# Reordered per-trip stages of the pipelined Mamba and mixture-of-experts kernel: router products, token ranking and placing, scan, and the share of expert work per trip

A Trainium2 kernel in Tile, reviewed for correctness before it was run.

## The reference

~~~python
import numpy as np
import jax
import jax.numpy as jnp
def _softmax(x, axis=-1):
    return jax.nn.softmax(x, axis=axis)
def _gelu(x):
    return jax.nn.gelu(x, approximate=True)
def _silu(x):
    return jax.nn.silu(x)
def _sigmoid(x):
    return jax.nn.sigmoid(x)
def _layernorm(x, axis=-1, eps=1e-05):
    m = jnp.mean(x, axis=axis, keepdims=True)
    v = jnp.var(x, axis=axis, keepdims=True)
    return (x - m) / jnp.sqrt(v + eps)
def _scatter_add(tgt, idx, src, axis=0):
    return tgt.at[idx].add(src)
def _segment_sum(src, seg, n):
    return jax.ops.segment_sum(src, seg, n)
kernel_name = 'mk_seq_postln_d1_jaxref_r4_a0e41a'
def setup_inputs(seed: int=0):
    np.random.seed(seed)
    _w = jnp.asarray
    def _L0_attn_setup():
        import jax, jax.numpy as jnp
        import numpy as np
        D_MODEL, D_STATE, D_CONV, EXPAND = (256, 16, 4, 2)
        D_INNER = EXPAND * D_MODEL
        BATCH, SEQ = (2, 1024)
        key = jax.random.key(seed)
        ks = jax.random.split(key, 6)
        s = 0.02
        return {'input_tensor': jax.random.normal(ks[0], (BATCH, SEQ, D_MODEL), jnp.float32), 'W_in': jax.random.normal(ks[1], (D_MODEL, 2 * D_INNER), jnp.float32) * s, 'conv_w': jax.random.normal(ks[2], (D_INNER, 1, D_CONV), jnp.float32) * s, 'conv_b': jnp.zeros((D_INNER,), jnp.float32), 'W_x': jax.random.normal(ks[3], (D_INNER, 2 * D_STATE + 1), jnp.float32) * s, 'A_log': jnp.log(jnp.arange(1, D_STATE + 1, dtype=jnp.float32)), 'D_param': jnp.ones((D_INNER,), jnp.float32), 'W_out': jax.random.normal(ks[4], (D_INNER, D_MODEL), jnp.float32) * s}
    _L0_attn_in = _L0_attn_setup()
    def _L0_ffn_setup():
        import jax, jax.numpy as jnp
        import numpy as np
        D_MODEL, D_FF, N_EXP = (256, 1024, 8)
        key = jax.random.key(seed)
        ks = jax.random.split(key, 8)
        s = lambda fan_in: 1.0 / np.sqrt(fan_in)
        x = jax.random.normal(ks[0], (4, 512, D_MODEL), dtype=jnp.float32)
        Wr = jax.random.uniform(ks[1], (N_EXP, D_MODEL), jnp.float32, -s(D_MODEL), s(D_MODEL))
        br = jax.random.uniform(ks[2], (N_EXP,), jnp.float32, -s(D_MODEL), s(D_MODEL))
        W1 = jax.random.uniform(ks[3], (N_EXP, D_FF, D_MODEL), jnp.float32, -s(D_MODEL), s(D_MODEL))
        b1 = jax.random.uniform(ks[4], (N_EXP, D_FF), jnp.float32, -s(D_MODEL), s(D_MODEL))
        W2 = jax.random.uniform(ks[5], (N_EXP, D_MODEL, D_FF), jnp.float32, -s(D_FF), s(D_FF))
        b2 = jax.random.uniform(ks[6], (N_EXP, D_MODEL), jnp.float32, -s(D_FF), s(D_FF))
        return {'x': x, 'Wr': Wr, 'br': br, 'W1': W1, 'b1': b1, 'W2': W2, 'b2': b2}
    _L0_ffn_in = _L0_ffn_setup()
    _d = {'L0_attn_input_tensor': _L0_attn_in['input_tensor'], 'L0_attn_W_in': _L0_attn_in['W_in'], 'L0_attn_conv_w': _L0_attn_in['conv_w'], 'L0_attn_conv_b': _L0_attn_in['conv_b'], 'L0_attn_W_x': _L0_attn_in['W_x'], 'L0_attn_A_log': _L0_attn_in['A_log'], 'L0_attn_D_param': _L0_attn_in['D_param'], 'L0_attn_W_out': _L0_attn_in['W_out'], 'L0_ffn_Wr': _L0_ffn_in['Wr'], 'L0_ffn_br': _L0_ffn_in['br'], 'L0_ffn_W1': _L0_ffn_in['W1'], 'L0_ffn_b1': _L0_ffn_in['b1'], 'L0_ffn_W2': _L0_ffn_in['W2'], 'L0_ffn_b2': _L0_ffn_in['b2']}
    _x0 = _d['L0_attn_input_tensor']
    _d['L0_attn_input_tensor'] = jax.random.normal(jax.random.fold_in(jax.random.key(seed), 1), (1, 4096, 256), dtype=_x0.dtype)
    del _x0
    return _d
def reference(L0_attn_input_tensor, L0_attn_W_in, L0_attn_conv_w, L0_attn_conv_b, L0_attn_W_x, L0_attn_A_log, L0_attn_D_param, L0_attn_W_out, L0_ffn_Wr, L0_ffn_br, L0_ffn_W1, L0_ffn_b1, L0_ffn_W2, L0_ffn_b2):
    def _L0_attn_ref(input_tensor, W_in, conv_w, conv_b, W_x, A_log, D_param, W_out):
        import jax, jax.numpy as jnp
        import numpy as np
        D_MODEL, D_STATE, D_CONV, EXPAND = (256, 16, 4, 2)
        D_INNER = EXPAND * D_MODEL
        BATCH, SEQ = (2, 1024)
        b, seq, _ = input_tensor.shape
        n = D_STATE
        xz = input_tensor @ W_in
        conv_in, gated = (xz[..., :D_INNER], xz[..., D_INNER:])
        y = jax.lax.conv_general_dilated(conv_in.transpose(0, 2, 1), conv_w, window_strides=(1,), padding=[(D_CONV - 1, 0)], dimension_numbers=('NCH', 'OIH', 'NCH'), feature_group_count=D_INNER) + conv_b[None, :, None]
        convolved = jax.nn.silu(y.transpose(0, 2, 1))
        x_dbl = convolved @ W_x
        delta = jax.nn.softplus(x_dbl[..., :1])
        Bm = x_dbl[..., 1:1 + n]
        Cm = x_dbl[..., 1 + n:]
        A = -jnp.exp(A_log)
        deltaA = jnp.exp(delta * A)
        deltaBx = delta * Bm * convolved[..., :n]
        def step(h, inp):
            dA, dBx, c = inp
            h = dA * h + dBx
            return (h, jnp.sum(h * c, axis=-1))
        h0 = jnp.zeros((b, n), convolved.dtype)
        _, ys = jax.lax.scan(step, h0, (deltaA.transpose(1, 0, 2), deltaBx.transpose(1, 0, 2), Cm.transpose(1, 0, 2)))
        ssm_out = ys.T[:, :, None]
        skip_out = ssm_out + convolved * D_param
        gated_out = skip_out * jax.nn.silu(gated)
        return gated_out @ W_out
    def _L0_ffn_ref(x, Wr, br, W1, b1, W2, b2):
        import jax, jax.numpy as jnp
        import numpy as np
        D_MODEL, D_FF, N_EXP = (256, 1024, 8)
        B, S, D = x.shape
        xf = x.reshape(-1, D)
        logits = xf @ Wr.T + br
        expert_idx = jnp.argmax(logits, axis=-1)
        h = jax.nn.relu(jnp.einsum('td,efd->etf', xf, W1) + b1[:, None, :])
        y = jnp.einsum('etf,edf->etd', h, W2) + b2[:, None, :]
        out = y[expert_idx, jnp.arange(xf.shape[0])]
        return out.reshape(B, S, D)
    x = L0_attn_input_tensor
    x = _layernorm(x + _L0_attn_ref(x, L0_attn_W_in, L0_attn_conv_w, L0_attn_conv_b, L0_attn_W_x, L0_attn_A_log, L0_attn_D_param, L0_attn_W_out), axis=-1)
    x = _layernorm(x + _L0_ffn_ref(x, L0_ffn_Wr, L0_ffn_br, L0_ffn_W1, L0_ffn_b1, L0_ffn_W2, L0_ffn_b2), axis=-1)
    return x
_drawn_inputs = setup_inputs
def setup_inputs(seed=0):
    import zlib
    import numpy as np
    out = dict(_drawn_inputs(seed))
    spreads = {'L0_attn_conv_b': (0.0, 0.354), 'L0_attn_D_param': (1.0, 0.6)}
    factors = {'L0_attn_W_in': 3.15,
     'L0_attn_conv_w': 8.0,
     'L0_attn_W_x': 8.0,
     'L0_attn_A_log': 8.0,
     'L0_attn_W_out': 2.937,
     'L0_ffn_b1': 4.035,
     'L0_ffn_b2': 3.17}
    for name, (base, spread) in spreads.items():
        noise = np.random.default_rng([zlib.crc32(name.encode()), seed]).standard_normal(out[name].shape)
        drawn = base * np.exp(spread * noise) if base else spread * noise
        out[name] = jnp.asarray(drawn.astype(out[name].dtype))
    for name, factor in factors.items():
        out[name] = (out[name] * factor).astype(out[name].dtype)
    return out
~~~

## The kernel before

This version passed the check below.

Parts that the change does not touch are left out, as marked.

~~~python
from contextlib import ExitStack
import concourse.bass as bass
import concourse.tile as tile
from concourse import mybir
from concourse._compat import with_exitstack
from concourse.masks import make_identity
F32 = mybir.dt.float32
I32 = mybir.dt.int32
BF16 = mybir.dt.bfloat16
F16 = mybir.dt.float16
AF = mybir.ActivationFunctionType
ALU = mybir.AluOpType
AX = mybir.AxisListType
PSUM = bass.MemoryType.PSUM
DRAM = bass.MemoryType.DRAM
P = 128
T, D = 4096, 256
DI, NS, KC = 512, 16, 4
NE, FF = 8, 1024
TB = 512
NB = T // TB
JT = TB // P
NT = T // P
DC = D // P
CC = DI // P
FC = FF // P
NSB = (T + NE * (P - 1)) // P
EARLY = {n: -(-(n * TB - NE * (P - 1)) // P) for n in (3, 5, 6)}
SURE = 32
WARM = 12
AHEAD = 2
SLOTS = 3
RUN = -(-(SURE - EARLY[6]) // SLOTS)
ROOM = (8, 8, 8, 48, 48)
EXTRA, LESS, MORE = len(ROOM), min(ROOM), max(ROOM)
LONG = {EARLY[6] + SLOTS * n: n for n in range(EXTRA)}
assert EXTRA <= RUN and sorted(ROOM) == list(ROOM)
SELDOM = SURE - 4
EPS = 1e-5
Q, H = 32, 64
OFF = 2 * NE * T
XW = 2 * NS + 1
O2 = DC * FF
OB = O2 + FC * D
OC = OB + FC
WROW = OC + D
RD, RB, RC = 0, 32, 64
NR = RC + NS
LOG_SERIES = (0.33333338, 0.19999444, 0.14308298, 0.1071537, 0.1214478)
# ... lines 50 to 67 left out
):
    nc = tc.nc
    ctx.enter_context(tc.manual_schedule(engines={mybir.EngineType.PE}))
    const = ctx.enter_context(tc.tile_pool(name="const", bufs=1))
    dram = ctx.enter_context(tc.tile_pool(name="dram", bufs=1, space=DRAM))
    ps = ctx.enter_context(tc.tile_pool(name="ps", bufs=3, space=PSUM))
    a2 = ctx.enter_context(tc.tile_pool(name="a2", bufs=2))
    a3 = ctx.enter_context(tc.tile_pool(name="a3", bufs=3))
    def bank(tag, name, bufs=None):
        return ps.tile([P, 512], F32, tag=tag, name=name, bufs=bufs)
    x1d = dram.tile([T + 1, D], F32, name="x1d")
    st = {}
    def load(i):
        xTb = a2.tile([P, DC, TB], F32, tag="xTb", name=f"xTb{i}")
# ... lines 82 to 84 left out
        xb = a2.tile([P, JT, D + NE], F32, tag="xb", name=f"xb{i}")
# ... lines 86 to 91 left out
    win = const.tile([P, DC, 2 * DI], F32, name="win")
# ... lines 93 to 102 left out
    cw = const.tile([P, CC, KC], F32, name="cw")
    nc.scalar.dma_start(cw, conv_w.rearrange("(c p) k -> p c k", p=P))
    cb = const.tile([P, CC], F32, name="cb")
    nc.scalar.dma_start(cb, conv_b)
    columns(slice(DI, 2 * DI))
    wr = const.tile([P, DC, Q], F32, name="wr")
    nc.vector.memset(wr, 0.0)
    nc.sync.dma_start(wr[:, :, 0:NE], WrT.rearrange("(c p) e -> p c e", p=P))
    wx = const.tile([P, CC, H], F32, name="wx")
    nc.vector.memset(wx, 0.0)
    al = const.tile([NS, 1], F32, name="al")
    dp = const.tile([P, CC], F32, name="dp")
    wout = const.tile([P, CC, D + NE], F32, name="wout")
    brb = const.tile([P, NE], F32, name="brb")
    nega = const.tile([NS, 1], F32, name="nega")
# ... lines 118 to 125 left out
    eps = const.tile([P, 1], F32, name="eps")
    nc.gpsimd.memset(eps, EPS)
    ident = const.tile([P, P], F32, name="ident")
    make_identity(nc, ident)
    ones = const.tile([P, P], F32, name="ones")
# ... lines 131 to 134 left out
    def iota(shape, pattern, base, channel, name, dtype=F32):
        t = const.tile(shape, dtype, name=name)
# ... lines 137 to 143 left out
    LH = NE * T // P // P
# ... lines 145 to 149 left out
    code = const.tile([P, NT], F32, name="code")
# ... lines 151 to 155 left out
    lists = const.tile([P, LH * P], F32, name="lists")
    nc.gpsimd.memset(lists, 0.0)
    oneb = const.tile([P, P], BF16, name="oneb")
    nc.vector.tensor_copy(oneb, ones)
    trib = const.tile([P, P], BF16, name="trib")
    nc.gpsimd.affine_select(
        trib, oneb, pattern=[[1, P]], compare_op=ALU.is_gt, fill=0.0, base=0,
        channel_multiplier=-1,
    )
    sr = const.tile([P, JT, NR], F32, name="sr")
    nc.gpsimd.memset(sr, 0.0)
    parts_ = const.tile([P, TB], F32, name="parts_")
    nc.gpsimd.memset(parts_, 0.0)
    ones8 = const.tile([P, NE], F32, name="ones8")
    nc.gpsimd.memset(ones8, 1.0)
    earlier = const.tile([P, NB + 1, NE], BF16, name="earlier")
# ... lines 172 to 175 left out
    def layernorm(pool, rows, done, name):
        n = rows.shape[0]
        st = pool.tile([P, 6], F32, tag="st", name=f"st{name}")[0:n, :]
        nc.vector.bn_stats(st, rows)
        mv = pool.tile([P, 2], F32, tag="mv", name=f"mv{name}")[0:n, :]
        nc.vector.bn_aggr(mv, st)
        sd = pool.tile([P, 1], F32, tag="sd", name=f"sd{name}")[0:n, :]
# ... lines 183 to 188 left out
    spare = const.tile([1, NSB - SURE], I32, name="spare")
    expertno = iota([P, NE], [[1, NE]], 0, 0, "expertno")
    r1 = ctx.enter_context(tc.tile_pool(name="r1", bufs=1))
    def order(b0, b):
        if b0 == EARLY[6] and b < SURE - b0:
            b = b % SLOTS * RUN + b // SLOTS
        return slice(b, b + 1)
    def table(b0, nb, columns, rows, early):
        def small(tag, shape, dtype=F32):
            return r1.tile([P, *shape], dtype, tag=tag, name=f"{tag}{b0}")
# ... lines 199 to 207 left out
        nc.vector.tensor_scalar(
            up, pn[:, 0:NE], 0.0 if early else float(P - 1), None, ALU.add
        )
        nc.vector.tensor_scalar(up, up, -P, None, ALU.bitwise_and)
        whole = small("whole", [NE])
        nc.vector.tensor_tensor(whole, up, taken, ALU.subtract)
        longer = 0 if early else EXTRA
        if longer:
            def down(tag, rows):
# ... lines 217 to 279 left out
        if not early:
            total = const.tile([1, 1], I32, name="total")
# ... lines 282 to 312 left out
        nc.vector.tensor_scalar(eb, eb, float(P), None, ALU.mult)
        if not early:
            nc.vector.tensor_scalar(
                spare, eb[0:1, SURE - b0 : NSB - b0], float((NE - 1) * P), None, ALU.min
# ... lines 317 to 322 left out
        widx = const.tile([P, nb], I32, name=f"widx{b0}")
# ... lines 324 to 331 left out
        def lookup():
# ... lines 333 to 343 left out
            tidx = const.tile([P, n], I32, name=f"tidx{b0}")
            nc.vector.scalar_tensor_tensor(tidx, codes, float(T), half, ALU.add, ALU.add)
            for b in range(nb):
                index[b0 + b] = rows, tidx[:, order(b0, b)]
            for b, x in LONG.items() if longer else ():
                further[b] = tidx[:, nb + x : nb + x + 1]
        return lookup
    m2 = ctx.enter_context(tc.tile_pool(name="m2", bufs=2))
    m3 = ctx.enter_context(tc.tile_pool(name="m3", bufs=3))
    held_weights = [const.tile([P, WROW], F32, name=f"we{n}") for n in range(SLOTS)]
    woutT = held_weights[-1][:, 0 : DC * DI].rearrange("p (c n) -> p c n", c=DC)
    def router_weights():
# ... lines 356 to 360 left out
        mean = const.tile([P, NE], F32, name="mean")
# ... lines 362 to 374 left out
    def prefetch(b):
        for n in range(b, min(b + AHEAD, SURE - 1) + 1):
            if n in index and n not in xgs:
                xgs[n] = m3.tile([P, D], F32, tag="xg", name=f"xg{n}", bufs=4)
                gather(xgs[n], *index[n])
                if n in LONG:
                    ends_[n] = a2.tile([P, CC, KC - 1 + TB], F32, tag="xc", name=f"long{n}")
                    ends_[n] = ends_[n].rearrange("p c t -> p (c t)")
                    gather(ends_[n][:, 0:D], index[n][0], further[n])
                    xgf[n] = ends_[n][:, 0:D]
            if n in weights and n not in wes:
                wes[n] = held_weights[n % SLOTS]
                nc.gpsimd.indirect_dma_start(
# ... lines 388 to 391 left out
    def more_of(b):
        return ROOM[LONG[b]] if b in LONG else 0
    def tile_of(b):
        return Q if more_of(b) <= Q else H
    def buffer(b):
        if b not in wide_:
            wide_[b] = a3.tile([P, CC, TB], F32, tag="sg", name=f"wide{b}")
            wide_[b] = wide_[b].rearrange("p c t -> p (c t)")
        return wide_[b]
    def seldom_rows():
        if not seldom_in:
            rows = a3.tile([P, CC, TB], F32, tag="cv", name="seldom")
            seldom_in.append(rows.rearrange("p c t -> p (c t)"))
        return seldom_in[0]
    def turn(b):
# ... lines 407 to 417 left out
        else:
            turned[b] = m2.tile([P, DC * P], F32, tag="xgT", name=f"xgT{b}")
# ... lines 420 to 426 left out
    def hidden(b, half):
        we, xgT, w = wes[b], turned[b], P + more_of(b)
        if half == 0:
            if b in LONG:
                hid[b] = buffer(b)[:, 0 : FC * w].rearrange("p (c t) -> p c t", t=w)
            else:
                hid[b] = m2.tile([P, FC, P], F32, tag="hT", name=f"hT{b}")
        hT = hid[b]
        per = 512 // P if b not in LONG else 2
        for first in range(half * FC // 2, (half + 1) * FC // 2, per):
            ph = bank("mm", f"ph{b}_{first}")
# ... lines 438 to 445 left out
            for n in range(per):
                fc = first + n
                bias = we[:, OB + fc : OB + fc + 1]
                if half == 0:
                    nc.scalar.activation(hT[:, fc, :], ph[:, n * w : (n + 1) * w], AF.Relu, bias=bias)
                else:
                    last[b] = nc.vector.tensor_scalar(
                        hT[:, fc, :], ph[:, n * w : (n + 1) * w], bias, 0.0, ALU.add, ALU.max
                    )
    def close(b, half):
# ... lines 456 to 476 left out
        xss[b] = m2.tile([P, D], F32, tag="xs", name=f"xs{b}")
# ... lines 478 to 481 left out
    def finish(b):
        we, py, xs = wes[b], open_[b], xss[b]
        r = m2.tile([P, D], F32, tag="r", name=f"r{b}")
        nc.vector.tensor_tensor(r, py[:, 0:D], xs, ALU.add)
        ys[b] = m2.tile([P, D], F32, tag="y", name=f"y{b}")
        layernorm(m2, r, ys[b], f"m{b}")
        if b in LONG:
# ... lines 489 to 491 left out
            for g in range(0, P, tile_of(b)):
                nc.vector.tensor_tensor(r, openf[b][g : g + m, 0:D], r if g else xs, ALU.add)
            layernorm(m2, r, yf[b], f"f{b}")
    def scatter(b):
        for rows, at in ((ys[b], index[b][1]), *(((yf[b], further[b][0 : more_of(b), :]),) if b in LONG else ())):
            moved = nc.gpsimd.indirect_dma_start(
                out=out, out_offset=bass.IndirectOffsetOnAxis(ap=at, axis=0),
                in_=rows, in_offset=None, bounds_check=T - 1, oob_is_err=False,
            )
            tc.declare_no_dep(moved.ins, group="rows", reason="blocks have no row in common")
            tc.add_to_no_dep_group("rows", moved.ins)
    def seldom():
        with tc.If(held[1] > (SURE - EARLY[6]) * P, preferred_fallthrough_block=False):
            with tc.For_i(0, NSB - SURE) as n:
# ... lines 506 to 513 left out
                one = m2.tile([P, D], F32, tag="y", name="seldom_x")
                nc.sync.dma_start(one, at)
                xgs[b] = one
                turn(b)
                for half in range(2):
                    hidden(b, half)
# ... lines 520 to 522 left out
    def blocks():
        nonlocal current
        for b in range(SURE):
# ... lines 526 to 533 left out
            if 0 < b:
                scatter(b - 1)
            for n in range(b + 2, NSB, 2) if b >= SURE - 2 else ():
                ys[n] = seldom_rows()[:, (n - SURE) * D : (n - SURE + 1) * D]
                scatter(n)
            if b not in turned:
                turn(b)
            hidden(b, 0)
            yield
            hidden(b, 1)
            yield
            if b + 1 in xgs and b + 1 < SURE:
                turn(b + 1)
            close(b, 0)
            yield
            close(b, 1)
            yield
    quarters = blocks()
    def expert(n=1):
        for _ in range(n):
            next(quarters)
# ... lines 555 to 561 left out
    def project(i, c):
        s = st[i]
        xTb = s["xTb"]
        if c == 0:
            if i == 0:
                s["xc"] = a2.tile([P, CC, KC - 1 + TB], F32, tag="xc", name="xc0")
                nc.gpsimd.memset(s["xc"][:, :, 0 : KC - 1], 0.0)
            s["cv"] = a3.tile([P, CC, TB], F32, tag="cv", name=f"cv{i}")
            s["sg"] = a3.tile([P, CC, TB], F32, tag="sg", name=f"sg{i}")
        xc, cv, sg = s["xc"], s["cv"], s["sg"]
        def products(c, at):
            if c not in banks:
                banks[c] = bank("mm", f"pm{i}_{c}")
            for dc in range(DC):
# ... lines 576 to 578 left out
                )
        if i == 0 and c < 2:
            if c == 0:
                for n in range(2):
                    products(n, slice(0, first))
            products(c, slice(first, TB))
        else:
            products(c, slice(0, TB))
        pm = banks.pop(c)
        if c >= CC:
            evicted = nc.scalar.activation(sg[:, c - CC, :], pm, AF.Silu)
        else:
            nc.scalar.copy(xc[:, c, KC - 1 :], pm)
            acc = a3.tile([P, TB], F32, tag="acc", name=f"acc{i}_{c}")
# ... lines 593 to 601 left out
        if c == CC and i + 1 < NB:
            after = st[i + 1]["xc"] = a2.tile(
# ... lines 604 to 606 left out
    def gauge(i):
# ... lines 608 to 615 left out
        s_["pxs"] = a2.tile([P, TB], F32, tag="pxs", name=f"pxs{i}", bufs=1)
        nc.scalar.copy(s_["pxs"], px)
    def gauge_out(i):
# ... lines 619 to 626 left out
        xd = a2.tile([P, JT, XW], F32, tag="xd", name=f"xd{i}", bufs=1)
        parts = a2.tile([P, JT, 2, XW], F32, tag="parts", name=f"parts{i}", bufs=1)
# ... lines 629 to 632 left out
        e = a2.tile([P, JT], F32, tag="e", name=f"e{i}")
# ... lines 634 to 639 left out
        s = a2.tile([P, JT], F32, tag="s", name=f"s{i}")
        nc.vector.tensor_scalar(s, e, 2.0, None, ALU.add)
        nc.vector.reciprocal(s, s)
        nc.vector.tensor_tensor(s, s, e, ALU.mult)
        w = a2.tile([P, JT], F32, tag="w", name=f"w{i}")
        nc.vector.tensor_tensor(w, s, s, ALU.mult)
        q = a2.tile([P, JT], F32, tag="q", name=f"q{i}")
        nc.vector.tensor_scalar(q, w, LOG_SERIES[-1], None, ALU.mult)
        for a in LOG_SERIES[-2::-1]:
            nc.vector.scalar_tensor_tensor(q, q, a, w, ALU.add, ALU.mult)
        nc.vector.scalar_tensor_tensor(q, q, 1.0, s, ALU.add, ALU.mult)
        delta = a2.tile([P, JT], F32, tag="delta", name=f"delta{i}")
        nc.vector.tensor_scalar(delta, x0, 0.0, None, ALU.max)
        nc.vector.scalar_tensor_tensor(
            sr[:, :, RD : RD + NS], by_state(q), 2.0, by_state(delta), ALU.mult, ALU.add
        )
        nc.vector.tensor_tensor(
            sr[:, :, RB : RB + NS], xd[:, :, 1 : 1 + NS], sr[:, :, RD : RD + NS], ALU.mult
        )
    def scan(i):
        s_, cv = st[i], st[i]["cv"]
        hbefore = st[i - 1]["h"] if i else None
        pt = bank("tr", f"pt{i}", 2)
        for j in range(JT):
            nc.tensor.transpose(pt[0:NR, j * P : (j + 1) * P], sr[:, j, :], ident)
        dA = a2.tile([NS, TB], F32, tag="dA", name=f"dA{i}", bufs=1)
        nc.scalar.activation(dA, pt[RD : RD + NS, :], AF.Exp, scale=nega)
        dBx = a2.tile([NS, TB], F32, tag="dBx", name=f"dBx{i}", bufs=1)
        nc.vector.tensor_tensor(dBx, pt[RB : RB + NS, :], cv[0:NS, 0, :], ALU.mult)
        h = a2.tile([NS, TB], F32, tag="h", name=f"h{i}")
        nc.vector.tensor_tensor_scan(
            h, dA, dBx, 0.0 if hbefore is None else hbefore[:, TB - 1 : TB],
            ALU.mult, ALU.add,
        )
        s_["h"] = h
        nc.vector.tensor_tensor(parts_[0:NS, :], pt[RC : RC + NS, :], h, ALU.mult)
        for n in range(2):
            this = slice(n * Q, n * Q + NS)
            nc.vector.tensor_tensor(
                parts_[(n + 1) * Q : (n + 1) * Q + NS, :], parts_[this, :], upper(this),
                ALU.subtract,
            )
    def upper(rows):
        return parts_[rows, :].bitcast(BF16).rearrange("p (t two) -> p t two", two=2)[:, :, 1]
    def gate(i):
        cv, sg = st[i]["cv"], st[i]["sg"]
        py = bank("o", f"py{i}")
        nc.tensor.matmul(py, lhsT=oneb, rhs=upper(slice(0, P)), start=True, stop=True)
        for c in range(CC):
            nc.vector.scalar_tensor_tensor(
                cv[:, c, :], cv[:, c, :], dp[:, c : c + 1], py, ALU.mult, ALU.add
            )
            eng = nc.vector if c == CC - 1 or (c % 2 and i >= NB - 2) else nc.gpsimd
            eng.tensor_tensor(sg[:, c, :], cv[:, c, :], sg[:, c, :], ALU.mult)
    rxs = {}
    def looked(i):
        return woutT if i == "w" else st[i]["xTb"]
    def look(i):
        prx = bank("tr", f"prx{i}", 2)
        n = TB // 2
        for dc in range(DC):
            for h in range(2):
                g = (2 * dc + h) * Q
                nc.tensor.matmul(
                    prx[g : g + Q, 0:n], lhsT=wr[:, dc, :],
                    rhs=looked(i)[:, dc, h * n : (h + 1) * n], start=True, stop=True,
                    tile_position=(0, g),
                )
        rxs[i] = a2.tile([P, n], F32, tag="rx", name=f"rx{i}")
        nc.scalar.copy(rxs[i], prx[:, 0:n])
    def look_out(i):
        pf = bank("tr", f"pf{i}", 2)
        for s in range(2):
            at = slice(s * P, (s + 1) * P)
            nc.tensor.transpose(pf[:, at], rxs[i][:, at], ident)
        pfv = pf[:, 0 : 2 * P].rearrange("p (s c h e) -> p s c h e", s=2, c=DC, h=2)
        rows = wout if i == "w" else st[i]["xb"]
        beside = rows[:, :, D : D + NE].rearrange("p (h s) e -> p h s e", s=2)
        parts = a2.tile([P, 2, DC, 2, NE], F32, tag="rparts", name=f"rparts{i}", bufs=1)
        for s in range(2):
            nc.scalar.copy(parts[:, s], pfv[:, s, :, :, 0:NE])
        turned_parts = parts.rearrange("p s c h e -> p c h s e")
        nc.vector.tensor_tensor(beside, turned_parts[:, 0], turned_parts[:, 1], ALU.add)
    def project_out(i, j):
        s_, sg, xb = st[i], st[i]["sg"], st[i]["xb"]
        po = bank("o", f"po{i}_{j}")
        for c in range(CC):
            nc.tensor.matmul(
                po[:, 0 : D + NE], lhsT=sg[:, c, j * P : (j + 1) * P], rhs=wout[:, c, :],
                start=(c == 0), stop=(c == CC - 1),
            )
        nc.vector.tensor_tensor(xb[:, j, :], po[:, 0 : D + NE], xb[:, j, :], ALU.add)
        if j == 0:
            s_["mv"] = a2.tile([P, JT, 2], F32, tag="mva", name=f"mva{i}")
        sta = a2.tile([P, 6], F32, tag="sta", name=f"sta{i}_{j}")
        nc.vector.bn_stats(sta, xb[:, j, 0:D])
        nc.vector.bn_aggr(s_["mv"][:, j, :], sta)
        if j < JT - 1:
            return
        mv = s_["mv"]
        sd = s_["sd"] = a2.tile([P, JT], F32, tag="sda", name=f"sda{i}")
        nc.scalar.activation(sd, mv[:, :, 1], AF.Sqrt, bias=eps)
        nc.vector.reciprocal(sd, sd)
        nm = a2.tile([P, JT], F32, tag="nma", name=f"nma{i}")
        nc.vector.scalar_tensor_tensor(nm, mv[:, :, 0], -1.0, sd, ALU.mult, ALU.mult)
        x1 = a2.tile([P, JT, D], F32, tag="x1", name=f"x1{i}", bufs=1)
        for j in range(JT):
            nc.scalar.activation(
                x1[:, j, :], xb[:, j, 0:D], AF.Identity,
                scale=sd[:, j : j + 1], bias=nm[:, j : j + 1],
            )
        nc.sync.dma_start(
            x1d[i * TB : (i + 1) * TB, :].rearrange("(j p) d -> p j d", p=P), x1
        )
    def choose(i):
        sd = st[i]["sd"]
        def by_expert(a):
            return a.unsqueeze(2).to_broadcast([P, JT, NE])
        def by_token(a):
            return a.unsqueeze(1).to_broadcast([P, JT, NE])
        lg = a2.tile([P, JT, NE], F32, tag="lg", name=f"lg{i}")
        nc.vector.tensor_tensor(lg, st[i]["xb"][:, :, D : D + NE], by_expert(sd), ALU.mult)
        nc.vector.tensor_tensor(lg, lg, by_token(brb), ALU.add)
        best = a2.tile([P, JT], F32, tag="best", name=f"best{i}")
        nc.vector.tensor_reduce(best, lg, AX.X, ALU.max)
        nc.vector.tensor_tensor(lg, lg, by_expert(best), ALU.is_equal)
        nc.vector.tensor_tensor(lg, lg, by_token(back), ALU.mult)
        nc.vector.tensor_reduce(best, lg, AX.X, ALU.max)
        oh = a2.tile([P, JT, NE], BF16, tag="oh", name=f"oh{i}")
        nc.vector.tensor_tensor(oh, by_token(back), by_expert(best), ALU.is_equal)
        here = a2.tile([P, NE], F32, tag="here", name=f"here{i}")
        nc.vector.tensor_reduce(here, oh.rearrange("p j e -> p e j"), AX.X, ALU.add)
        nc.vector.tensor_tensor(earlier[:, i + 1, :], earlier[:, i, :], here, ALU.add)
        st[i]["oh"], st[i]["best"] = oh, best
    def rank(i):
        oh, best = st[i]["oh"], st[i]["best"]
        pr = bank("tr", f"pr{i}", 2)
        prv = pr[:, 0 : JT * NE]
        nc.tensor.matmul(
            prv, lhsT=trib, rhs=oh.rearrange("p j e -> p (j e)"), start=True, stop=False
        )
        ohr = oh.rearrange("p j e -> p (j e)")
        for n in range(JT - 1, 0, -1):
            nc.tensor.matmul(
                prv[:, n * NE :], lhsT=oneb, rhs=ohr[:, 0 : (JT - n) * NE], start=False, stop=False
            )
        nc.tensor.matmul(
            prv.rearrange("p (j e) -> p j e", e=NE), lhsT=oneb,
            rhs=earlier[:, i, :].unsqueeze(1).to_broadcast([P, JT, NE]), start=False, stop=True,
        )
        rk = a2.tile([P, JT, NE], F32, tag="rk", name=f"rk{i}")
        nc.vector.tensor_tensor(rk, prv.rearrange("p (j e) -> p j e", e=NE), oh, ALU.mult)
        nc.vector.tensor_reduce(best, rk, AX.X, ALU.add)
        at = a2.tile([P, JT], I32, tag="at", name=f"at{i}")
        nc.vector.tensor_copy(at, best)
        col = a2.tile([P, JT], I32, tag="col", name=f"col{i}")
        nc.vector.tensor_scalar(col, at, P - 1, None, ALU.bitwise_and)
        row = a2.tile([P, JT], F32, tag="row", name=f"row{i}")
        nc.vector.tensor_tensor(row, best, col, ALU.subtract)
        rowh = a2.tile([P, JT, LH * P], F16, tag="rowh", name=f"rowh{i}", bufs=1)
        colh = a2.tile([P, JT, P], F16, tag="colh", name=f"colh{i}", bufs=1)
        nc.vector.tensor_tensor(
            colh, lcol.unsqueeze(1).to_broadcast([P, JT, P]),
            col.unsqueeze(2).to_broadcast([P, JT, P]), ALU.is_equal,
        )
        for j in range(JT):
            (nc.vector if i >= NB - 3 else nc.gpsimd).tensor_scalar(
                rowh[:, j, :], lrow, row[:, j : j + 1],
                code[:, i * JT + j : i * JT + j + 1], ALU.is_equal, ALU.mult,
            )
        st[i]["rowh"], st[i]["colh"] = rowh, colh
    def place(i):
        rowh, colh = st[i]["rowh"], st[i]["colh"]
        pz = bank("tr", f"pz{i}", 2)
        for h in range(LH):
            for j in range(JT):
                nc.tensor.matmul(
                    pz[:, h * P : (h + 1) * P], lhsT=rowh[:, j, h * P : (h + 1) * P],
                    rhs=colh[:, j, :], start=(j == 0), stop=(j == JT - 1),
                )
        nc.vector.tensor_tensor(lists, lists, pz[:, 0 : LH * P], ALU.add)
    lookups = {}
    def blocks_of(i):
        done = len(weights)
        if i + 1 in EARLY:
            lookups[i] = table(done, EARLY[i + 1] - done, i + 1, (i + 1) * TB, True)
        elif i == NB - 1:
            lookups[i] = table(done, NSB - done, NB, T + 1, False)
        prefetch(current)
    def tokens_of(i):
        if i in lookups:
            lookups[i]()
            prefetch(current)
    def have(i):
        return 0 <= i < NB
    for k in range(NB):
        if have(k + 1):
            load(k + 1)
        if k == 0:
            load_later()
        a, b, c = k - 1, k - 2, k - 3
        fill = {NB - 2: (0, 0, 0, 0, 0, 0, 2, 2), NB - 1: (1, 1, 2, 1, 1, 1, 1, 1)}.get(k, (0,) * 8)
        project(k, 0)
        if have(c):
            project_out(c, JT - 2)
        expert(fill[0])
        project(k, 1)
        if have(c):
            project_out(c, JT - 1)
            choose(c)
        if have(a):
            load_rows(a)
        if have(a):
            gauge(a)
            look(k)
        if k == 1:
            look("w")
        expert(fill[1])
        project(k, 2)
        if have(b):
            gate(b)
        if k == 0:
            router_weights()
        if have(c - 1):
            tokens_of(c - 1)
        expert(fill[2])
        project(k, 3)
        if have(a):
            gauge_out(a)
        taps(k, CC - 1)
        expert(fill[3])
        project(k, 4)
        if have(c):
            rank(c)
        expert(fill[4])
        project(k, 5)
        if have(c):
            blocks_of(c)
        if k == 0:
            look(k)
        expert(fill[5])
        project(k, 6)
        if k == NB - 2:
            turn(0)
        if have(b):
            project_out(b, 0)
        expert(fill[6])
        project(k, 7)
        if have(b):
            project_out(b, 1)
        if have(c):
            place(c)
        if have(a):
            look_out(a)
        if k == 1:
            look_out("w")
        if have(a):
            scan(a)
        expert(fill[7])
    a, b, c = NB - 1, NB - 2, NB - 3
    project_out(c, JT - 2)
    expert()
    project_out(c, JT - 1)
    choose(c)
    load_rows(a)
    gauge(a)
    expert()
    gate(b)
    expert()
    tokens_of(c - 1)
    gauge_out(a)
    expert(2)
    project_out(b, 0)
    expert()
    rank(c)
    project_out(b, 1)
    expert()
    blocks_of(c)
    project_out(b, 2)
    expert()
    look_out(a)
    scan(a)
    expert()
    project_out(b, 3)
    choose(b)
    expert()
    place(c)
    expert()
    gate(a)
    expert(2)
    tokens_of(c)
    expert(2)
    rank(b)
    project_out(a, 0)
    expert()
    project_out(a, 1)
    expert()
    project_out(a, 2)
    expert()
    place(b)
    project_out(a, 3)
    choose(a)
    expert(4)
    rank(a)
    expert(2)
    blocks_of(a)
    expert(3)
    place(a)
    expert(3)
    tokens_of(a)
    for _ in quarters:
        if current == SELDOM - 3 and len(held) == 1:
            held += nc.values_load_multi_w_load_instructions(
                held[0], min_val=0, max_val=NSB * P, bass_reorder=False
            )[1]
    scatter(SURE - 1)
def kernel(**inputs):
    import concourse.bacc as bacc
    import numpy as np
    from concourse.bass_utils import run_bass_kernel_spmd
    def given(name):
        return np.asarray(inputs[name])
    x = given("L0_attn_input_tensor").reshape(T, D)
    w1 = given("L0_ffn_W1").reshape(NE, FF, DC, P).transpose(0, 3, 2, 1).reshape(NE * P, DC * FF)
    w2 = given("L0_ffn_W2").reshape(NE, D, FC, P).transpose(0, 3, 2, 1).reshape(NE * P, FC * D)
    b1 = given("L0_ffn_b1").reshape(NE, FC, P).transpose(0, 2, 1).reshape(NE * P, FC)
    b2 = np.broadcast_to(given("L0_ffn_b2")[:, None, :], (NE, P, D)).reshape(NE * P, D)
    arrays = {
        "x": x,
        "xT": x.T,
        "W_in": given("L0_attn_W_in"),
        "conv_w": given("L0_attn_conv_w").reshape(DI, KC),
        "conv_b": given("L0_attn_conv_b").reshape(CC, P).T,
        "W_x": given("L0_attn_W_x"),
        "A_log": given("L0_attn_A_log").reshape(NS, 1),
        "D_param": given("L0_attn_D_param").reshape(CC, P).T,
        "W_out": given("L0_attn_W_out"),
        "W_outT": given("L0_attn_W_out").T,
        "WrT": given("L0_ffn_Wr").T,
        "br": given("L0_ffn_br").reshape(1, NE),
        "experts": np.concatenate([w1, w2, b1, b2], axis=1),
    }
    arrays = {f"in_{k}": np.ascontiguousarray(v) for k, v in arrays.items()}
    nc = bacc.Bacc("TRN2", target_bir_lowering=False, num_devices=1)
    args = [
        nc.dram_tensor(k, v.shape, mybir.dt.from_np(v.dtype), kind="ExternalInput").ap()
        for k, v in arrays.items()
    ]
    args.append(nc.dram_tensor("out_0", (T, D), F32, kind="ExternalOutput").ap())
    with tile.TileContext(nc) as tc:
        mamba_moe(tc, *args)
    r = run_bass_kernel_spmd(nc, [arrays], core_ids=[0])
    return r.results[0]["out_0"].reshape(1, T, D)
~~~

## The change

The change spreads the tensor engine's small jobs more evenly between the eight projection chunks of each trip, so that no transpose or ranking product waits for a vector result that has only just been started. Placing a block's tokens moves into the next trip, and ranking and table building move later in the trip. The scan goes ahead of the router's transposes, and the one-time product of the router with the output weights is made and turned inside trip 1. Expert quarters are shifted from trip `NB - 2` to trip `NB - 1` to fit the new order.

~~~diff
--- before.py
+++ after.py
@@ -837,9 +837,10 @@
             load(k + 1)
         if k == 0:
             load_later()
         a, b, c = k - 1, k - 2, k - 3
-        fill = {NB - 2: (0, 0, 0, 0, 0, 0, 2, 2), NB - 1: (1, 1, 2, 1, 1, 1, 1, 1)}.get(k, (0,) * 8)
+        fill = {NB - 2: (0, 0, 0, 0, 0, 0, 0, 2), NB - 1: (2, 1, 2, 1, 1, 1, 1, 1)}.get(k, (0,) * 8)
+        soon = k == NB - 1
         project(k, 0)
         if have(c):
             project_out(c, JT - 2)
         expert(fill[0])
@@ -848,54 +849,59 @@
             project_out(c, JT - 1)
             choose(c)
         if have(a):
             load_rows(a)
-        if have(a):
             gauge(a)
             look(k)
-        if k == 1:
-            look("w")
         expert(fill[1])
         project(k, 2)
         if have(b):
             gate(b)
         if k == 0:
             router_weights()
+        if k == 1:
+            look("w")
         if have(c - 1):
-            tokens_of(c - 1)
+            place(c - 1)
         expert(fill[2])
         project(k, 3)
         if have(a):
             gauge_out(a)
         taps(k, CC - 1)
         expert(fill[3])
         project(k, 4)
-        if have(c):
+        if have(c - 1):
+            tokens_of(c - 1)
+        if k == 1:
+            look_out("w")
+        if have(c) and soon:
             rank(c)
         expert(fill[4])
         project(k, 5)
-        if have(c):
+        if have(c) and soon:
             blocks_of(c)
         if k == 0:
             look(k)
         expert(fill[5])
         project(k, 6)
-        if k == NB - 2:
-            turn(0)
+        if have(c) and not soon:
+            rank(c)
         if have(b):
             project_out(b, 0)
         expert(fill[6])
         project(k, 7)
         if have(b):
             project_out(b, 1)
         if have(c):
-            place(c)
-        if have(a):
-            look_out(a)
-        if k == 1:
-            look_out("w")
+            if soon:
+                place(c)
+            else:
+                blocks_of(c)
         if have(a):
             scan(a)
+            look_out(a)
+        if fill[7] and not soon:
+            turn(0)
         expert(fill[7])
     a, b, c = NB - 1, NB - 2, NB - 3
     project_out(c, JT - 2)
     expert()
@@ -904,22 +910,21 @@
     load_rows(a)
     gauge(a)
     expert()
     gate(b)
-    expert()
     tokens_of(c - 1)
     gauge_out(a)
     expert(2)
     project_out(b, 0)
     expert()
+    project_out(b, 1)
+    expert()
     rank(c)
-    project_out(b, 1)
     expert()
     blocks_of(c)
     project_out(b, 2)
-    expert()
+    scan(a)
     look_out(a)
-    scan(a)
     expert()
     project_out(b, 3)
     choose(b)
     expert()
~~~

## The check

The check is the build for the chip, then a run in the instruction-level simulator with its race detector on. The run must end, and the outputs must be finite and agree with the reference within bounds. The ways it can end:

A. it passes
B. a data race: two accesses to the same memory (SBUF, PSUM or DRAM) that nothing orders, a PSUM bank conflict among them
C. a semaphore race: a wait that different increments can meet, or an increment or clear that is not ordered with a wait and can change what the wait sees
D. deadlock or hang: instructions wait on each other for ever, whether the build finds the cycle, the simulator stops, or the run times out
E. NaN or inf turns up in an output or on the way
F. wrong values: finite, but they differ from the reference by more than the check allows
G. a read of memory that was never written or still holds another tile's data, or an access out of bounds
H. the build refuses the kernel: no space, an operand or instruction that the hardware rules do not allow, or a check of the builder such as low-precision accumulation
I. the chip stops the program with an error

## The review, before the run

The tensor engine is under `tc.manual_schedule(engines={mybir.EngineType.PE})`, so its instructions issue in code order. Any move can therefore close a cycle with a tile slot. Of the tags whose first writes or last reads moved, the following were counted.

**Tag `rx` (least trust).** `rxs[i] = a2.tile([P, n], F32, tag="rx", ...)` passes no `bufs`, and `a2` has `bufs=2`, so there are two slots. The writer is `nc.scalar.copy(rxs[i], prx[:, 0:n])` in `look`. The last reader is `nc.tensor.transpose(pf[:, at], rxs[i][:, at], ident)` in `look_out`.

- Trip 0: `if k == 0: look(k)` writes rx0 and takes slot 1.
- Trip 1, after `project(1, 1)`: `look(1)` writes rx1 and takes slot 2.
- Trip 1, after `project(1, 2)`: `look("w")` wants a third slot. It can only come from rx0, read in `look_out(0)` at the end of trip 1, or from rx1, read at the end of trip 2.
- Trip 1, after `project(1, 4)`: `look_out("w")` now puts transposes of rxw on the tensor engine.
- Trip 1, end: `scan(0)`, then `look_out(0)`.

In the old order `look_out(a)` came immediately before `look_out("w")`. The copy into rxw could wait, with its product held in one `tr` bank, until `look_out(0)` freed rx0.

In the new order, the transposes of rxw wait for the copy into rxw. That copy waits for rx0 to be released, and the release waits for `look_out(0)`, which stands behind the rxw transposes in the tensor engine's order. This is a cycle.

Reordering would not rescue it. pfw and pf0 share tag `tr`, and pfw is first written ahead of pf0 in the code. Nothing else frees rx0 or rx1 early, because a release needs all of the tile's accessors. The build should find this.

**Steady state of `rx`.** In trips from 2 on, `look(k)` writes rx{k} while rx{k-1} lives until `look_out(a)`. That is two live tiles in two slots, and it is safe.

**`tr` banks.** `mm` 3, `o` 3 and `tr` 2 make 8 banks. Swapping `scan(a)` and `look_out(a)` is harmless: pt reads `sr`, pf reads rx{a}, and neither needs the other.

**`rowh`/`colh`, `bufs=1`.** `rank(c)` in trip k is followed by `place(c - 1)` in trip k+1, before the next `rank`. At trip 7 the order is `place(3)`, `rank(4)`, `place(4)`. In the tail it is rank 5, place 5, rank 6, place 6, rank 7, place 7. Each tile is read before the next one is written.

**`lists` and tables.** Trip 5 builds the table for i=2. Trip 6 runs `place(2)` and then `tokens_of(2)`. Trip 7 runs `blocks_of(4)` and `place(4)`, and the tail calls `tokens_of(4)` before `place(5)`. Every block is placed once and in order.

**`best`, `oh`.** Both are written in `choose(c)` and read in `rank(c)` of the same trip. Two slots suffice.

**Expert quarters.** 2 in trip 6 and 10 in trip 7 make 12, against 13 before. EARLY is 5, 13 and 17 blocks. `tokens_of(4)` comes after 14 quarters, and block 5 is first needed at quarter 21. `tokens_of(5)` comes at 24, and block 13 is first needed at quarter 53. The final `tokens_of(7)` comes at 41, and block 17 is first needed at quarter 69. This is safe.

**`turn(0)`.** It runs when `fill[7] and not soon`, which is true only in trip 6. That is after `tokens_of(2)` has started the gather through `prefetch`, so `xgs[0]` exists.

**`woutT`.** It aliases `held_weights[-1]`. `look("w")` reads it in trip 1, and expert weights arrive in trip 5 at the earliest. Tile orders the two.

**`wout` columns `D:D+NE`.** `look_out("w")` writes them in trip 1, and `project_out(0, 0)` first reads them in trip 2.

**Numerics.** No arithmetic changed.

Chances: A 4%, B 1%, C 0.5%, D 91%, E 0.5%, F 1%, G 1%, H 0.8%, I 0.2%.

Forecast: D

## The result

The version deadlocked.

~~~text
DeadlockException: Deadlock detected!
Tile xb2_258 (needed by I-624, InstDMACopy from kernel.py::88) is waiting for a slot of tag 'xb' of pool 'a2' (bufs=2); all of that tag's slots are held by xb0_73, xb1_169.
Tile xTb3_401 (needed by I-402, InstDMACopy from kernel.py::84) is waiting for a slot of tag 'xTb' of pool 'a2' (bufs=2); all of that tag's slots are held by xTb1_167, xTb2_256.
Tile rxw_309 (needed by I-310, InstTensorCopy from kernel.py::709) is waiting for a slot of tag 'rx' of pool 'a2' (bufs=2); all of that tag's slots are held by rx0_246, rx1_292.
If the tiles on a line above must be live at the same time, raise bufs= for their tag or give some of them another tag.
  line 994, in kernel: with tile.TileContext(nc) as tc:
~~~

## The repair

A later version passed the same check. Against the failing version:

~~~diff
--- before.py
+++ after.py
@@ -699,19 +699,19 @@
         n = TB // 2
         for dc in range(DC):
             for h in range(2):
                 g = (2 * dc + h) * Q
                 nc.tensor.matmul(
                     prx[g : g + Q, 0:n], lhsT=wr[:, dc, :],
                     rhs=looked(i)[:, dc, h * n : (h + 1) * n], start=True, stop=True,
                     tile_position=(0, g),
                 )
-        rxs[i] = a2.tile([P, n], F32, tag="rx", name=f"rx{i}")
+        rxs[i] = a2.tile([P, n], F32, tag="rx", name=f"rx{i}", bufs=3)
         nc.scalar.copy(rxs[i], prx[:, 0:n])
     def look_out(i):
         pf = bank("tr", f"pf{i}", 2)
         for s in range(2):
             at = slice(s * P, (s + 1) * P)
             nc.tensor.transpose(pf[:, at], rxs[i][:, at], ident)
         pfv = pf[:, 0 : 2 * P].rearrange("p (s c h e) -> p s c h e", s=2, c=DC, h=2)
         rows = wout if i == "w" else st[i]["xb"]
         beside = rows[:, :, D : D + NE].rearrange("p (h s) e -> p h s e", s=2)
~~~

## Why

**The fault.** `look` takes its tile with `rxs[i] = a2.tile([P, n], F32, tag="rx", name=f"rx{i}")`. There is no `bufs` argument and pool `a2` has `bufs=2`, so the tag has two slots. A slot is free again only after the last reader of its tile, which is `nc.tensor.transpose(pf[:, at], rxs[i][:, at], ident)` in `look_out(i)`. The tensor engine is under `tc.manual_schedule(engines={mybir.EngineType.PE})`, so it issues in code order.

**Order of events in the failing version:**

1. Trip 0, after `project(k, 5)`: `look(0)` writes rx0, the first slot.
2. Trip 1, after `project(k, 1)`: `look(1)` writes rx1, the second slot.
3. Trip 1, after `project(k, 2)`: `look("w")` makes its products and then needs a third slot for the copy into rxw.
4. Trip 1, after `project(k, 4)`: `look_out("w")` puts the transposes that read rxw on the tensor engine.
5. End of trip 1, after `scan(0)`: `look_out(0)` holds the transposes that would release rx0.
6. End of trip 2: `look_out(1)` would release rx1.

In code order the waiter (step 3) stands before both releases (steps 5 and 6). The transposes of step 4 wait for the copy of step 3, and the copy waits for a slot. The slot waits for step 5, which cannot pass step 4 on the tensor engine. The cycle is closed. The message shows the slot wait in it: rxw waits for tag `rx`, "all of that tag's slots are held by rx0_246, rx1_292".

**Why the earlier version passed.** It also asked for rxw while rx0 and rx1 were live. There `look_out(a)` stood directly before `look_out("w")`, so the tensor engine could reach the transposes of rx0 without needing rxw. The copy was merely late. The decisive move is `look_out("w")` to a place ahead of `look_out(0)`. Moving `look("w")` behind `project(k, 2)` does not close the cycle, because rxw was already the third tile of its tag.

**The other two lines of the message are consequences.** `load(3)` is called at the top of trip 2 and needs a slot of `xTb`. One holder, xTb1, belongs to the projections of block 1, and those for chunks 5 to 7 stand behind step 4. For `xb`, xb0 is still wanted by `look_out(0)`, `project_out(0, …)` and `choose(0)`, all behind the jam. The repair leaves both tags at two slots and passes, which settles that neither was a fault of its own.

**The repair.** Its only changed line adds `bufs=3` to tag `rx`. Now rx0, rx1 and rxw each have a slot, the copy of step 3 runs at once, and steps 4 and 5 proceed in order. Three is the peak. rxw is done after `look_out("w")` and rx0 after `look_out(0)`, so trip 2 needs only rx1 and rx2. This is a cure, at a price of 256 fp32 values, 1 KiB per partition.

The moves of `rank`, `blocks_of`, `place`, `turn(0)` and `scan`, and the new `fill`, all stay in the passing version and had no part in the fault. Putting `look_out("w")` back behind `look_out(0)` should also break the cycle (not run).

The source line of I-624 is among the lines left out, so the exact place where xb2 is first written stays open.

## On a chip

The build stops with the exception on leaving the `TileContext`, so no program reaches a chip. If the same order were emitted with real waits, the copy into rxw and the tensor engine would wait on each other for ever; the Trainium skill's "Debugging Trainium Hangs" names an unsatisfiable set of semaphore waits as a cause of a hang (not run).

## The review in hindsight

The review was right about the letter and the cause. The deciding step was to list the tiles of tag `rx` in the order in which the code first writes them and to set each beside its last reader: rx0 and rx1 hold both slots, rxw is third, and `look_out(0)` comes only at the end of trip 1. It then compared the two orders and saw that `look_out("w")` had passed in front of `look_out(0)` on an engine with a fixed order. The message names the same waiter and the same two holders.

What it cleared was also borne out. The `tr` banks, `rowh`/`colh`, `lists`, the expert quarters, `turn(0)` and `woutT` are unchanged in the version that passes. The review did not foresee the `xb` and `xTb` lines of the message, but these only follow from the jam it described.

## What to carry to other kernels

When work is reordered on an engine whose order is fixed, list every tile tag whose last reader moved, and count the tiles live at each first write against `bufs`. A late slot need not deadlock while the engine can still reach the instruction that frees it; it does once a reader of the waiting tile is placed ahead of that instruction on the same engine. Count one-off uses of a loop's tag separately, since a tag that fits the steady state can be one slot short in the single trip that borrows it. In a message with several waiting tiles, look for the line that closes a cycle by itself; the others may only be stuck behind it.
